# A change to a kernel

A Trainium2 kernel in raw Bass. Each change is traced through the code before it is run; then its result is given, and at the end why.

## The inputs

The reference program's inputs, by name, type and shape:

~~~text
x: float32 [32, 128, 512]
cond_1024: float32 [32, 512]
L0_cond_Wx: float32 [512, 2048]
L0_cond_Wh: float32 [512, 2048]
L0_cond_b: float32 [2048]
L1_cond_W_z: float32 [512, 512]
L1_cond_U_z: float32 [512, 512]
L1_cond_C_z: float32 [512, 512]
L1_cond_b_z: float32 [512]
L1_cond_W_r: float32 [512, 512]
L1_cond_U_r: float32 [512, 512]
L1_cond_C_r: float32 [512, 512]
L1_cond_b_r: float32 [512]
L1_cond_W: float32 [512, 512]
L1_cond_U: float32 [512, 512]
L1_cond_C: float32 [512, 512]
L1_cond_b: float32 [512]
~~~

## The kernel

This version passes the check below.

~~~python
import concourse.bass as bass
from concourse import mybir
from contextlib import ExitStack
def lstm_then_gru(nc, x, cond, wx, wh, b0, w_z, u_z, c_z, b_z, w_r, u_r, c_r, b_r, w_h, u_h, c_h, b_h, out):
    f32 = mybir.dt.float32
    f16 = mybir.dt.float16
    i32 = mybir.dt.int32
    ALU = mybir.AluOpType
    ACT = mybir.ActivationFunctionType
    AX = mybir.AxisListType
    B, T, D = x.shape
    P = 128
    K = D // P
    J = P // B
    GL, GG = 4, 3
    U = 8
    LAG = 2
    F = 8
    Q = 4
    NG = T // Q
    HI, LO = 0, 1
    PASSES = [(HI, HI), (HI, LO), (LO, HI)]
    NS = 6
    SLAB = 2048
    assert T % U == 0 and J == K == 4 and U == 2 * Q and F == 2 * Q
    EXPONENT = 0x7F800000
    TOP = 14
    DOWN = 32
    LEAST = 2.0 ** (-2 * (16 + DOWN))
    HALF_BITS = float((129 + 2 * DOWN) << 22)
    def inverse_bits(n):
        return float((2 * 127 + n) << 23)
    def natural(a, t):
        return a[:, t:t + Q, :].rearrange("b t (k j p) -> j b (t k) p", k=K, j=J)
    with ExitStack() as ctx:
        def sbuf(name, shape, dt=f32):
            return ctx.enter_context(nc.sbuf_tensor(name, shape, dt))
        def psum(name, shape, dt=f32):
            return ctx.enter_context(nc.psum_tensor(name, shape, dt))
        def sem(name):
            return ctx.enter_context(nc.semaphore(name))
        wx2 = sbuf("wx2", [P, 2, K, GL * D], f16)
        wh2 = sbuf("wh2", [P, 2, K, GL * D], f16)
        w12 = sbuf("w12", [P, 2, K, GG, D], f16)
        u12 = sbuf("u12", [P, 2, K, GG, D], f16)
        stage = sbuf("stage", [P, NS, SLAB])
        sums = sbuf("sums", [P, 2 * K + 2 * GG])
        raw = sbuf("raw", [P, 3])
        ones = sbuf("ones", [P, P])
        names = ["a_wx", "a_wh", "a_w", "a_u", "dummy", "larger", "inv_larger"]
        cols = sbuf("cols", [P, len(names)])
        col = {name: cols[:, n:n + 1] for n, name in enumerate(names)}
        powers = sbuf("powers", [P, 4])
        factors = sbuf("factors", [P, 4])
        undo = sbuf("undo", [P, 2])
        base = sbuf("base", [P, 2, 3])
        sc = sbuf("sc", [P, 2, 6])
        def a_x(r): return sc[:, r, 0:1]
        def a_h(r): return sc[:, r, 1:2]
        def r_l(r): return sc[:, r, 2:3]
        def a_y(r): return sc[:, r, 3:4]
        def a_g(r): return sc[:, r, 4:5]
        def r_g(r): return sc[:, r, 5:6]
        term0 = sbuf("term0", [P, GL, P])
        term1 = sbuf("term1", [P, GG * P])
        x_nat = sbuf("x_nat", [P, 2, Q * P])
        xT = sbuf("xT", [P, 2, Q * P])
        x2T = sbuf("x2T", [P, 2, 2, Q * P], f16)
        gates = sbuf("gates", [P, GL * P])
        ifo = gates[:, 0:3 * P]
        tg_cell = sbuf("tg_cell", [P, 2 * P])
        cell = tg_cell[:, P:2 * P]
        ig_fc = sbuf("ig_fc", [P, 2 * P])
        tanh_c = sbuf("tanh_c", [P, P])
        h_nat = sbuf("h_nat", [P, P])
        hT = sbuf("hT", [P, 2, P])
        h2T = sbuf("h2T", [P, 2, P], f16)
        h0T = sbuf("h0T", [P, P])
        yT = sbuf("yT", [P, Q, P])
        y_scaled = sbuf("y_scaled", [P, 2, P])
        y2T = sbuf("y2T", [P, Q, 2, P], f16)
        zr = sbuf("zr", [P, 2 * P])
        rg = sbuf("rg", [P, P])
        rgT = sbuf("rgT", [P, P])
        rg2T = sbuf("rg2T", [P, 2, P], f16)
        rg_f32 = sbuf("rg_f32", [P, P])
        keep = sbuf("keep", [P, P])
        cand = sbuf("cand", [P, P])
        zc = sbuf("zc", [P, P])
        g_nat = sbuf("g_nat", [P, P])
        gT = sbuf("gT", [P, 2, P])
        g2T = sbuf("g2T", [P, 2, P], f16)
        g_f32 = sbuf("g_f32", [P, P])
        oT = sbuf("oT", [P, 2, Q, P])
        o_nat = sbuf("o_nat", [P, 2, Q * P])
        ps_l = [psum(f"ps_l{n}", [P, GL * P]) for n in range(2)]
        ps_g = [psum(f"ps_g{n}", [P, GL * P]) for n in range(2)]
        ps_c = psum("ps_c", [P, GL * P])
        ps_bound = psum("ps_bound", [P, GL * P])
        ps_squares = psum("ps_squares", [P, GL * P])
        h0_in = sem("h0_in")
        x_in = [sem(f"x_in{n}") for n in range(2)]
        wx_in = [sem(f"wx_in{k}") for k in range(K)]
        wh_in = [sem(f"wh_in{k}") for k in range(K)]
        w1_in = [sem(f"w1_in{g}") for g in range(GG)]
        u1_in = [sem(f"u1_in{g}") for g in range(GG)]
        c1_in = [sem(f"c1_in{g}") for g in range(GG)]
        bias0_in = sem("bias0_in")
        bias1_in = sem("bias1_in")
        out_done = [sem(f"out_done{n}") for n in range(2)]
        zeroed = sem("zeroed")
        table_up = sem("table_up")
        wx_squares, wh_squares, w1_squares, u1_squares = (sem(f"{n}_squares") for n in ("wx", "wh", "w1", "u1"))
        squares_ps = sem("squares_ps")
        link_done = sem("link_done")
        wx_scale, wh_scale, w1_scale, u1_scale = (sem(f"{n}_scale") for n in ("wx", "wh", "w1", "u1"))
        wx_hi, wh_hi, w1_hi, u1_hi = (sem(f"{n}_hi") for n in ("wx", "wh", "w1", "u1"))
        wx_split, wh_split, w1_split, u1_split = (sem(f"{n}_split") for n in ("wx", "wh", "w1", "u1"))
        h0T_done = sem("h0T_done")
        cond_ps = sem("cond_ps")
        raw_x = sem("raw_x")
        bound_ps = sem("bound_ps")
        base_done = sem("base_done")
        scl_done = sem("scl_done")
        scg_done = sem("scg_done")
        xT_done = sem("xT_done")
        x_hi = sem("x_hi")
        x_lo = sem("x_lo")
        gates_ps = sem("gates_ps")
        tg_sum = sem("tg_sum")
        ifo_sum = sem("ifo_sum")
        ifo_done = sem("ifo_done")
        ig_fc_done = sem("ig_fc_done")
        cell_done = sem("cell_done")
        tanh_c_done = sem("tanh_c_done")
        h_done = sem("h_done")
        hT_done = sem("hT_done")
        h_hi = sem("h_hi")
        h_lo = sem("h_lo")
        yT_done = sem("yT_done")
        y_scaled_done = sem("y_scaled_done")
        y_hi = sem("y_hi")
        y_lo = sem("y_lo")
        zr_ps = sem("zr_ps")
        zr_sum = sem("zr_sum")
        zr_done = sem("zr_done")
        rg_done = sem("rg_done")
        rgT_done = sem("rgT_done")
        rg_hi = sem("rg_hi")
        rg_lo = sem("rg_lo")
        keep_done = sem("keep_done")
        cand_ps = sem("cand_ps")
        cand_sum = sem("cand_sum")
        cand_done = sem("cand_done")
        zc_done = sem("zc_done")
        g_done = sem("g_done")
        gT_done = sem("gT_done")
        g_hi = sem("g_hi")
        g_lo = sem("g_lo")
        rg_f32_done = sem("rg_f32_done")
        g_f32_done = sem("g_f32_done")
        oT_done = sem("oT_done")
        o_done = sem("o_done")
        block = ctx.enter_context(nc.Block())
        T_SQUARES, T_SCALE, T_SPLIT = LAG, LAG + GG, LAG + GG + 1
        assert T_SPLIT + GG <= F + LAG
        def ticks(tick):
            for t in range(T + LAG):
                tick(t, t % U, t // U)
        def runs_lstm(t):
            return t < T
        def runs_gru(t):
            return t >= LAG
        def slab(n):
            return stage[:, n % NS, :]
        def rows(j):
            return slice(B * j, B * j + B)
        def by_gate(n):
            return slab(n).rearrange("p (k n) -> p k n", k=K)
        N_WX, N_WH, N_W, N_C, N_U = 0, K, 2 * K, 2 * K + GG, 2 * K + 2 * GG
        @block.sync
        def _(sp):
            for j in range(J):
                sp.dma_start(h_nat[rows(j), :].rearrange("b (k p) -> b k p", k=K), cond.rearrange("b (k j p) -> j b k p", k=K, j=J)[j]
                             ).then_inc(h0_in, 16)
            def load(t, r):
                for j in range(J):
                    sp.dma_start(x_nat[rows(j), r, :].rearrange("b (n p) -> b n p", p=B), natural(x, t)[j]
                                 ).then_inc(x_in[r], 16)
            def load_gate(n, w, done):
                sp.dma_start(by_gate(n), w.rearrange("(k p) n -> p k n", p=P)).then_inc(done, 16)
            load(0, 0)
            for k in range(K):
                sp.dma_start(slab(N_WX + k), wx[P * k:P * k + P, :]).then_inc(wx_in[k], 16)
            load(Q, 1)
            for k in range(K):
                if N_WH + k >= NS:
                    sp.wait_ge(wx_split, N_WH + k - NS + 1)
                sp.dma_start(slab(N_WH + k), wh[P * k:P * k + P, :]).then_inc(wh_in[k], 16)
            for g, w in enumerate((w_z, w_r, w_h)):
                if N_W + g - NS < K:
                    sp.wait_ge(wx_split, N_W + g - NS + 1)
                else:
                    sp.wait_ge(wh_split, N_W + g - NS - N_WH + 1)
                load_gate(N_W + g, w, w1_in[g])
            for g, w in enumerate((c_z, c_r, c_h)):
                sp.wait_ge(wh_split, N_C + g - NS - N_WH + 1)
                load_gate(N_C + g, w, c1_in[g])
            for g, w in enumerate((u_z, u_r, u_h)):
                sp.wait_ge(w1_split, N_U + g - NS - N_W + 1)
                load_gate(N_U + g, w, u1_in[g])
            def store(t, r, group):
                sp.wait_ge(o_done, group + 1)
                for j in range(J):
                    sp.dma_start(natural(out, t)[j], o_nat[rows(j), r, :].rearrange("b (n p) -> b n p", p=B)
                                 ).then_inc(out_done[r], 16)
            def tick(t, n, i):
                q, r = n % Q, n // Q
                group = 2 * i + r
                if q == 0 and (group + 2 < NG):
                    sp.wait_ge(xT_done, group + 1)
                    load(t + 2 * Q, r)
                if q == 1 and (t >= 2 * Q + 1):
                    store(t - (2 * Q + 1), r, group - 2)
            ticks(tick)
            store(T - Q, (NG - 1) % 2, NG - 1)
            for r in range(2):
                sp.wait_ge(out_done[r], 16 * J * (NG // 2 + 1))
        @block.gpsimd
        def _(pool):
            for r in range(2):
                pool.sem_inc(out_done[r], 16 * J)
            def add_out(s, m, group):
                pool.wait_ge(gT_done, s + 1)
                r, q = m // Q, m % Q
                if q == 0 and (s >= 2 * Q):
                    pool.wait_ge(o_done, group - 1)
                nc.gpsimd.tensor_tensor(oT[:, r, q, :], yT[:, q, :], gT[:, m % 2, :], ALU.add).then_inc(oT_done, 1)
            def tick(t, n, i):
                q, r = n % Q, n // Q
                group = 2 * i + r
                if t > LAG:
                    m = (n - LAG - 1) % U
                    add_out(t - LAG - 1, m, (t - LAG - 1) // Q)
                if runs_lstm(t):
                    pool.wait_ge(hT_done, t + 1)
                    if q == 0:
                        pool.wait_ge(xT_done, group + 1)
                    nc.gpsimd.tensor_tensor(yT[:, q, :], xT[:, r, P * q:P * q + P], hT[:, n % 2, :], ALU.add
                                            ).then_inc(yT_done, 1)
                    pool.wait_ge(yT_done, t + 1)
                    pool.wait_ge(scg_done, group + 1)
                    nc.gpsimd.tensor_scalar(y_scaled[:, n % 2, :], yT[:, q, :], a_y(r), None, ALU.mult
                                            ).then_inc(y_scaled_done, 1)
                    pool.wait_ge(y_hi, t + 1)
                    nc.gpsimd.tensor_tensor(y2T[:, q, LO, :], y_scaled[:, n % 2, :], y2T[:, q, HI, :], ALU.subtract
                                            ).then_inc(y_lo, 1)
            ticks(tick)
            add_out(T - 1, (T - 1) % U, NG - 1)
        @block.scalar
        def _(act):
            for j in range(J):
                act.dma_start(term0[rows(j), :, :].rearrange("b g (k p) -> b (g k) p", k=K),
                              b0.rearrange("(o n j p) -> j o n p", o=1, n=GL * K, j=J)[j].to_broadcast([B, GL * K, B])
                              ).then_inc(bias0_in, 16)
            for g, b in enumerate((b_z, b_r, b_h)):
                for j in range(J):
                    act.dma_start(term1[rows(j), P * g:P * g + P].rearrange("b (k p) -> b k p", k=K),
                                  b.rearrange("(o k j p) -> j o k p", o=1, k=K, j=J)[j].to_broadcast([B, K, B])
                                  ).then_inc(bias1_in, 16)
            act.wait_ge(zeroed, 1)
            nc.scalar.activation(col["dummy"], col["dummy"], ACT.Sigmoid).then_inc(table_up, 1)
            def total(w2, value, n, done):
                nc.scalar.activation(w2, value, ACT.Square, scale=2.0 ** -DOWN, accum_out=sums[:, n:n + 1]).then_inc(done, 1)
            def hi_part(w2, value, scale, done):
                nc.scalar.mul(w2, value, scale).then_inc(done, 1)
            for k in range(K):
                act.wait_ge(wx_in[k], 16)
                total(wx2[:, LO, k, :], slab(N_WX + k), k, wx_squares)
            act.wait_ge(wx_scale, 1)
            hi_part(wx2[:, HI, 1, :], slab(N_WX + 1), col["a_wx"], wx_hi)
            hi_part(wx2[:, HI, 2, :], slab(N_WX + 2), col["a_wx"], wx_hi)
            act.wait_ge(wh_in[0], 16)
            total(wh2[:, LO, 0, :], slab(N_WH), K, wh_squares)
            hi_part(wx2[:, HI, 3, :], slab(N_WX + 3), col["a_wx"], wx_hi)
            for k in range(1, K):
                act.wait_ge(wh_in[k], 16)
                total(wh2[:, LO, k, :], slab(N_WH + k), K + k, wh_squares)
            act.wait_ge(wh_scale, 1)
            act.wait_ge(scl_done, 1)
            act.wait_ge(xT_done, 1)
            nc.scalar.mul(x2T[:, 0, HI, :], xT[:, 0, :], a_x(0)).then_inc(x_hi, 1)
            for k in range(1, K):
                hi_part(wh2[:, HI, k, :], slab(N_WH + k), col["a_wh"], wh_hi)
            for g in range(GG):
                act.wait_ge(w1_in[g], 16)
                total(w12[:, LO, :, g, :], by_gate(N_W + g), 2 * K + g, w1_squares)
            def tick(t, n, i):
                s, q, r = t - LAG, n % Q, n // Q
                group = 2 * i + r
                if runs_lstm(t):
                    act.wait_ge(tg_sum, t + 1)
                    nc.scalar.activation(tg_cell[:, 0:P], gates[:, 3 * P:4 * P], ACT.Tanh)
                    act.wait_ge(ifo_sum, t + 1)
                    nc.scalar.activation(ifo, ifo, ACT.Sigmoid).then_inc(ifo_done, 1)
                if runs_gru(t):
                    act.wait_ge(zr_sum, s + 1)
                    nc.scalar.activation(zr[:], zr[:], ACT.Sigmoid).then_inc(zr_done, 1)
                if runs_lstm(t):
                    act.wait_ge(cell_done, t + 2)
                    nc.scalar.activation(tanh_c[:], cell, ACT.Tanh).then_inc(tanh_c_done, 1)
                    if t == 0:
                        act.wait_ge(w1_scale, 1)
                        for g in range(GG):
                            hi_part(w12[:, HI, :, g, :], by_gate(N_W + g), col["a_w"], w1_hi)
                    act.wait_ge(y_scaled_done, t + 1)
                    if t >= Q:
                        act.wait_ge(zr_ps, t - Q + 1)
                    nc.scalar.copy(y2T[:, q, HI, :], y_scaled[:, n % 2, :]).then_inc(y_hi, 1)
                if q == 1 and (group + 1 < NG):
                    act.wait_ge(xT_done, group + 2)
                    act.wait_ge(scl_done, group + 2)
                    if t >= Q:
                        act.wait_ge(gates_ps, t - 1)
                    nc.scalar.mul(x2T[:, 1 - r, HI, :], xT[:, 1 - r, :], a_x(1 - r)).then_inc(x_hi, 1)
                if runs_gru(t):
                    act.wait_ge(cand_sum, s + 1)
                    nc.scalar.activation(cand[:], cand[:], ACT.Tanh).then_inc(cand_done, 1)
                if T_SQUARES <= t < T_SQUARES + GG:
                    g = t - T_SQUARES
                    act.wait_ge(u1_in[g], 16)
                    total(u12[:, LO, :, g, :], by_gate(N_U + g), 2 * K + GG + g, u1_squares)
                if T_SCALE <= t < T_SCALE + GG:
                    g = t - T_SCALE
                    act.wait_ge(u1_scale, 1)
                    hi_part(u12[:, HI, :, g, :], by_gate(N_U + g), col["a_u"], u1_hi)
            ticks(tick)
        @block.vector
        def _(dve):
            nc.vector.memset(col["dummy"], 0.0).then_inc(zeroed, 1)
            nc.vector.memset(ones[:], 1.0).then_inc(zeroed, 1)
            nc.vector.memset(cell, 0.0).then_inc(cell_done, 1)
            nc.vector.memset(g_nat[:], 0.0).then_inc(g_done, 1)
            links = [0]
            def link(instruction):
                links[0] += 1
                instruction.then_inc(link_done, 1)
                dve.wait_ge(link_done, links[0])
            def inverse(to, of, n):
                return nc.vector.tensor_scalar(to.bitcast(i32), of.bitcast(i32), -1.0, inverse_bits(n), ALU.mult, ALU.add)
            def power(to, of):
                return nc.vector.tensor_scalar(to.bitcast(i32), of.bitcast(i32), EXPONENT, None, ALU.bitwise_and)
            def weight_scale(n, first, count, name, done):
                dve.wait_ge(squares_ps, n + 1)
                to = powers[:, n:n + 1]
                link(nc.vector.tensor_reduce(to, ps_squares[:, first:first + count], AX.X, ALU.add))
                link(nc.vector.tensor_scalar(to, to, LEAST, None, ALU.max))
                link(power(to, to))
                link(nc.vector.tensor_scalar(to.bitcast(i32), to.bitcast(i32), 0.5, HALF_BITS, ALU.mult, ALU.add))
                link(power(to, to))
                inverse(col[name], to, TOP).then_inc(done, 1)
                dve.wait_ge(done, 1)
            def common(n, w):
                link(nc.vector.tensor_tensor(col["larger"], powers[:, n:n + 1], powers[:, n + 1:n + 2], ALU.max))
                link(inverse(col["inv_larger"], col["larger"], 0))
                nc.vector.tensor_scalar(undo[:, w:w + 1], col["larger"], 2.0 ** (-2 * TOP), None, ALU.mult)
                link(nc.vector.tensor_scalar(factors[:, n:n + 2], powers[:, n:n + 2], col["inv_larger"], None, ALU.mult))
            def hi_part(hi, value, scale):
                return nc.vector.tensor_scalar(hi, value, scale, None, ALU.mult)
            def lo_part(lo, value, scale, hi):
                return nc.vector.scalar_tensor_tensor(lo, value, scale, hi, ALU.mult, ALU.subtract)
            def undone(to, ps, scale, term):
                return nc.vector.scalar_tensor_tensor(to, ps, scale, term, ALU.mult, ALU.add)
            def lstm_scales(r, group):
                dve.wait_ge(bound_ps, max(group + 1, 2))
                t0, t1, a = (base[:, r, c:c + 1] for c in range(3))
                nc.vector.tensor_scalar(t0, ps_bound[:, r:r + 1], 1.0, None, ALU.add).then_inc(base_done, 1)
                dve.wait_ge(base_done, 3 * group + 1)
                power(t1, t0).then_inc(base_done, 1)
                dve.wait_ge(base_done, 3 * group + 2)
                inverse(a, t1, TOP).then_inc(base_done, 1)
                dve.wait_ge(base_done, 3 * group + 3)
                nc.vector.tensor_scalar(sc[:, r, 0:2], factors[:, 0:2], a, None, ALU.mult)
                nc.vector.tensor_scalar(sc[:, r, 2:3], undo[:, 0:1], t1, None, ALU.mult).then_inc(scl_done, 1)
            def gru_scales(r, group):
                if group < F // Q:
                    nc.vector.tensor_scalar(a_y(r), base[:, r, 2:3], 1.0, None, ALU.mult)
                    link(nc.vector.tensor_scalar(r_g(r), powers[:, 2:3], base[:, r, 1:2], 2.0 ** (-2 * TOP), ALU.mult, ALU.mult))
                    inverse(a_g(r), r_g(r), 0).then_inc(scg_done, 1)
                else:
                    nc.vector.tensor_scalar(sc[:, r, 3:5], factors[:, 2:4], base[:, r, 2:3], None, ALU.mult)
                    nc.vector.tensor_scalar(r_g(r), undo[:, 1:2], base[:, r, 1:2], None, ALU.mult).then_inc(scg_done, 1)
            def largest(r):
                nc.vector.tensor_reduce(raw[:, r:r + 1], x_nat[:, r, :], AX.X, ALU.max, apply_absolute_value=True
                                        ).then_inc(raw_x, 1)
            def turn(r):
                nc.vector.transpose(xT[:, r, :], x_nat[:, r, :]).then_inc(xT_done, 1)
            dve.wait_ge(h0_in, 16 * J)
            link(nc.vector.tensor_reduce(raw[:, 2:3], h_nat[:], AX.X, ALU.max, apply_absolute_value=True))
            nc.vector.transpose(h0T[:], h_nat[:]).then_inc(h0T_done, 1)
            dve.wait_ge(x_in[0], 16 * J)
            link(nc.vector.tensor_reduce(raw[:, 0:1], x_nat[:, 0, :], AX.X, ALU.max, apply_absolute_value=True))
            nc.vector.tensor_tensor(raw[:, 0:1], raw[:, 0:1], raw[:, 2:3], ALU.max).then_inc(raw_x, 1)
            turn(0)
            weight_scale(0, 0, K, "a_wx", wx_scale)
            for k in range(K):
                if k == 0:
                    link(hi_part(wx2[:, HI, k, :], slab(N_WX + k), col["a_wx"]))
                else:
                    dve.wait_ge(wx_hi, k)
                lo_part(wx2[:, LO, k, :], slab(N_WX + k), col["a_wx"], wx2[:, HI, k, :]).then_inc(wx_split, 1)
            dve.wait_ge(x_in[1], 16 * J)
            largest(1)
            weight_scale(1, K, K, "a_wh", wh_scale)
            common(0, 0)
            lstm_scales(0, 0)
            dve.wait_ge(scl_done, 1)
            dve.wait_ge(h0T_done, 1)
            hi_part(h2T[:, HI, :], h0T[:], a_h(0)).then_inc(h_hi, 1)
            dve.wait_ge(h_hi, 1)
            lo_part(h2T[:, LO, :], h0T[:], a_h(0), h2T[:, HI, :]).then_inc(h_lo, 1)
            dve.wait_ge(x_hi, 1)
            lo_part(x2T[:, 0, LO, :], xT[:, 0, :], a_x(0), x2T[:, 0, HI, :]).then_inc(x_lo, 1)
            for k in range(K):
                if k == 0:
                    link(hi_part(wh2[:, HI, k, :], slab(N_WH + k), col["a_wh"]))
                else:
                    dve.wait_ge(wh_hi, k)
                lo_part(wh2[:, LO, k, :], slab(N_WH + k), col["a_wh"], wh2[:, HI, k, :]).then_inc(wh_split, 1)
            def split_w(g):
                dve.wait_ge(w1_hi, g + 1)
                lo_part(w12[:, LO, :, g, :], by_gate(N_W + g), col["a_w"], w12[:, HI, :, g, :]).then_inc(w1_split, 1)
            def split_u(g):
                dve.wait_ge(u1_hi, g + 1)
                lo_part(u12[:, LO, :, g, :], by_gate(N_U + g), col["a_u"], u12[:, HI, :, g, :]).then_inc(u1_split, 1)
            dve.wait_ge(bias0_in, 16 * J)
            def after_sums(t):
                if t == 0:
                    weight_scale(2, 2 * K, GG, "a_w", w1_scale)
                    gru_scales(0, 0)
                if t == 1:
                    split_w(2)
                if t == LAG:
                    dve.wait_ge(bias1_in, 16 * GG * J)
                    dve.wait_ge(cond_ps, 1)
                    link(nc.vector.tensor_tensor(term1[:], ps_c[:, 0:GG * P], term1[:], ALU.add))
            def after_state(t):
                if t == 0:
                    split_w(0)
                    split_w(1)
            def after_splits(t):
                if t == T_SCALE:
                    weight_scale(3, 2 * K + GG, GG, "a_u", u1_scale)
                    common(2, 1)
                if T_SPLIT <= t < T_SPLIT + GG:
                    split_u(t - T_SPLIT)
            def turn_out(r, group):
                dve.wait_ge(oT_done, Q * group + Q)
                nc.vector.transpose(o_nat[:, r, :], oT[:, r].rearrange("p t c -> p (t c)")).then_inc(o_done, 1)
            def tick(t, n, i):
                s, q, r = t - LAG, n % Q, n // Q
                group = 2 * i + r
                m = (n - LAG) % U
                r_s = m // Q
                r_h = (n + 1) % U // Q
                r_n = (m + 1) % U // Q
                lstm, gru = runs_lstm(t), runs_gru(t)
                if lstm:
                    if q == 0:
                        dve.wait_ge(scl_done, group + 1)
                    dve.wait_ge(gates_ps, t + 1)
                    undone(gates[:, 3 * P:4 * P], ps_l[n % 2][:, 3 * P:4 * P], r_l(r), term0[:, 3, :]).then_inc(tg_sum, 1)
                    undone(ifo, ps_l[n % 2][:, 0:3 * P], r_l(r), term0[:, 0:3, :].rearrange("p g c -> p (g c)")
                           ).then_inc(ifo_sum, 1)
                after_sums(t)
                if gru:
                    if m % Q == 0:
                        dve.wait_ge(scg_done, (group if m // Q == r else group - 1) + 1)
                    dve.wait_ge(zr_ps, s + 1)
                    undone(zr[:], ps_g[n % 2][:, 0:2 * P], r_g(r_s), term1[:, 0:2 * P]).then_inc(zr_sum, 1)
                if lstm:
                    dve.wait_ge(ifo_done, t + 1)
                    dve.wait_ge(cell_done, t + 1)
                    nc.vector.tensor_tensor(ig_fc[:], gates[:, 0:2 * P], tg_cell[:], ALU.mult).then_inc(ig_fc_done, 1)
                    dve.wait_ge(ig_fc_done, t + 1)
                    nc.vector.tensor_tensor(cell, ig_fc[:, 0:P], ig_fc[:, P:2 * P], ALU.add).then_inc(cell_done, 1)
                if gru:
                    dve.wait_ge(zr_done, s + 1)
                    dve.wait_ge(g_done, s + 1)
                    if s > 0:
                        nc.vector.tensor_tensor(rg[:], zr[:, P:2 * P], g_nat[:], ALU.mult).then_inc(rg_done, 1)
                        dve.wait_ge(rg_done, s)
                        nc.vector.transpose(rgT[:], rg[:]).then_inc(rgT_done, 1)
                        dve.wait_ge(rgT_done, s)
                    if 0 < s < F:
                        nc.vector.tensor_scalar(rg_f32[:], rgT[:], a_g(r_s), None, ALU.mult).then_inc(rg_f32_done, 1)
                    if s >= F:
                        hi_part(rg2T[:, HI, :], rgT[:], a_g(r_s)).then_inc(rg_hi, 1)
                        dve.wait_ge(rg_hi, s - F + 1)
                        lo_part(rg2T[:, LO, :], rgT[:], a_g(r_s), rg2T[:, HI, :]).then_inc(rg_lo, 1)
                if lstm:
                    dve.wait_ge(tanh_c_done, t + 1)
                    nc.vector.tensor_tensor(h_nat[:], gates[:, 2 * P:3 * P], tanh_c[:], ALU.mult).then_inc(h_done, 1)
                    dve.wait_ge(h_done, t + 1)
                    if t >= 2:
                        dve.wait_ge(yT_done, t - 1)
                    nc.vector.transpose(hT[:, n % 2, :], h_nat[:]).then_inc(hT_done, 1)
                if lstm and t != T - 1:
                    if (n + 1) % Q == 0:
                        dve.wait_ge(scl_done, group + 2)
                    dve.wait_ge(hT_done, t + 1)
                    hi_part(h2T[:, HI, :], hT[:, n % 2, :], a_h(r_h)).then_inc(h_hi, 1)
                    dve.wait_ge(h_hi, t + 2)
                    lo_part(h2T[:, LO, :], hT[:, n % 2, :], a_h(r_h), h2T[:, HI, :]).then_inc(h_lo, 1)
                after_state(t)
                if gru:
                    nc.vector.scalar_tensor_tensor(keep[:], zr[:, 0:P], 1.0, g_nat[:], ALU.subtract, ALU.mult
                                                   ).then_inc(keep_done, 1)
                after_splits(t)
                if q == 0 and group + 1 < NG:
                    if t >= Q:
                        dve.wait_ge(yT_done, t)
                    turn(1 - r)
                    lstm_scales(1 - r, group + 1)
                if q == 1 and (t >= 2 * Q + 1):
                    dve.wait_ge(out_done[r], 16 * J * i)
                    turn_out(r, group - 2)
                if q == 2 and (group + 1 < NG):
                    dve.wait_ge(x_hi, group + 2)
                    lo_part(x2T[:, 1 - r, LO, :], xT[:, 1 - r, :], a_x(1 - r), x2T[:, 1 - r, HI, :]).then_inc(x_lo, 1)
                    if t >= 2 * Q:
                        dve.wait_ge(cand_sum, t - 2)
                    gru_scales(1 - r, group + 1)
                if q == 3 and (group + 2 < NG):
                    dve.wait_ge(x_in[r], 16 * J * (i + 2))
                    largest(r)
                if gru:
                    if s > 0:
                        dve.wait_ge(cand_ps, s)
                    undone(cand[:], ps_g[n % 2][:, 2 * P:3 * P], r_g(r_s), term1[:, 2 * P:3 * P]).then_inc(cand_sum, 1)
                    dve.wait_ge(cand_done, s + 1)
                    nc.vector.tensor_tensor(zc[:], zr[:, 0:P], cand[:], ALU.mult).then_inc(zc_done, 1)
                    dve.wait_ge(zc_done, s + 1)
                    dve.wait_ge(keep_done, s + 1)
                    nc.vector.tensor_tensor(g_nat[:], zc[:], keep[:], ALU.subtract).then_inc(g_done, 1)
                    dve.wait_ge(g_done, s + 2)
                    if t >= LAG + 2:
                        dve.wait_ge(oT_done, s - 1)
                    nc.vector.transpose(gT[:, n % 2, :], g_nat[:]).then_inc(gT_done, 1)
                    if t != T + LAG - 1:
                        dve.wait_ge(gT_done, s + 1)
                        if (m + 1) % Q == 0:
                            dve.wait_ge(scg_done, (group if (m + 1) % U // Q == r else group + 1) + 1)
                        if s + 1 < F:
                            nc.vector.tensor_scalar(g_f32[:], gT[:, n % 2, :], a_g(r_n), None, ALU.mult
                                                    ).then_inc(g_f32_done, 1)
                        else:
                            hi_part(g2T[:, HI, :], gT[:, n % 2, :], a_g(r_n)).then_inc(g_hi, 1)
                            dve.wait_ge(g_hi, s + 2 - F)
                            lo_part(g2T[:, LO, :], gT[:, n % 2, :], a_g(r_n), g2T[:, HI, :]).then_inc(g_lo, 1)
            ticks(tick)
            dve.wait_ge(out_done[(NG - 1) % 2], 16 * J * (NG // 2))
            turn_out((NG - 1) % 2, NG - 1)
        @block.tensor
        def _(pe):
            by_pass = [(a, b, k) for a, b in PASSES for k in range(K)]
            by_chunk = [(a, b, k) for k in range(K) for a, b in PASSES]
            def product(bank, c0, c1, moving, still, first, last, opens, closes, steps=by_pass):
                for a, b, k in steps[first:last]:
                    for j in range(J):
                        mm = nc.tensor.matmul(bank[B * j:B * j + B, c0:c1].rearrange("p (n c) -> p n c", c=B),
                                              still(a, k), moving(b, k, j),
                                              start=opens and (a, b, k) == steps[0],
                                              stop=closes and (a, b, k) == steps[-1], skip_group_check=True)
                return mm
            def as_split(bank, moving, still, split, opens, closes):
                for k in range(K):
                    pe.wait_ge(split, k + 1)
                    mm = product(bank, 0, GL * P, moving, still, 3 * k, 3 * k + 3, opens, closes, by_chunk)
                return mm
            def wx_of(b, k, j):
                return wx2[:, b, k, :].rearrange("p (n j c) -> p j n c", j=J, c=B)[:, j]
            def wh_of(b, k, j):
                return wh2[:, b, k, :].rearrange("p (n j c) -> p j n c", j=J, c=B)[:, j]
            def w_of(b, k, j):
                return w12[:, b, k, :, :].rearrange("p g (n j c) -> p j (g n) c", j=J, c=B)[:, j]
            def u_of(g0, g1):
                return lambda b, k, j: u12[:, b, k, g0:g1, :].rearrange("p g (n j c) -> p j (g n) c", j=J, c=B)[:, j]
            def x_of(r, q):
                return lambda a, k: x2T[:, r, a, P * q + B * k:P * q + B * k + B]
            def y_of(q):
                return lambda a, k: y2T[:, q, a, B * k:B * k + B]
            def state_of(s2T):
                return lambda a, k: s2T[:, a, B * k:B * k + B]
            HALF, WAIT = 6, 8
            END = len(by_pass)
            def bound(r, group):
                pe.wait_ge(raw_x, group + 1)
                nc.tensor.matmul(ps_bound[:, r:r + 1], ones[:], raw[:, r:r + 1], start=True, stop=True).then_inc(bound_ps, 1)
            def squares(done, first, count):
                pe.wait_ge(done, count)
                nc.tensor.matmul(ps_squares[:, first:first + count], ones[:], sums[:, first:first + count],
                                 start=True, stop=True).then_inc(squares_ps, 1)
            def as_loaded(bank, gates_of, state, closes):
                for g in gates_of:
                    for k in range(K):
                        for j in range(J):
                            mm = nc.tensor.matmul(bank[rows(j), P * g:P * g + P].rearrange("p (n c) -> p n c", c=B),
                                                  state[:, B * k:B * k + B],
                                                  by_gate(N_U + g)[:, k, :].rearrange("p (n j c) -> p j n c", j=J, c=B)[:, j],
                                                  start=False, stop=closes and (g, k) == (gates_of[-1], K - 1),
                                                  skip_group_check=True)
                return mm
            pe.wait_ge(zeroed, 2)
            bound(0, 0)
            squares(wx_squares, 0, K)
            bound(1, 1)
            squares(wh_squares, K, K)
            pe.wait_ge(x_lo, 1)
            as_split(ps_l[0], wx_of, x_of(0, 0), wx_split, True, False)
            def tick(t, n, i):
                s, q, r = t - LAG, n % Q, n // Q
                group = 2 * i + r
                lstm, gru = runs_lstm(t), runs_gru(t)
                if lstm:
                    if t == 0:
                        pe.wait_ge(h_lo, 1)
                        done = as_split(ps_l[0], wh_of, state_of(h2T), wh_split, False, True)
                    else:
                        pe.wait_ge(h_hi, t + 1)
                        product(ps_l[n % 2], 0, GL * P, wh_of, state_of(h2T), 0, WAIT, False, False)
                        pe.wait_ge(h_lo, t + 1)
                        done = product(ps_l[n % 2], 0, GL * P, wh_of, state_of(h2T), WAIT, END, False, True)
                    done.then_inc(gates_ps, 1)
                if t == 0:
                    squares(w1_squares, 2 * K, GG)
                if t == T_SCALE:
                    squares(u1_squares, 2 * K + GG, GG)
                recurs = gru and s > 0
                if recurs and s < F:
                    if s == 1:
                        for g in range(GG):
                            pe.wait_ge(u1_in[g], 16)
                    pe.wait_ge(g_f32_done, s)
                    as_loaded(ps_g[n % 2], (0, 1), g_f32, True).then_inc(zr_ps, 1)
                elif recurs:
                    if s == F:
                        pe.wait_ge(u1_split, GG)
                    pe.wait_ge(g_hi, s - F + 1)
                    product(ps_g[n % 2], 0, 2 * P, u_of(0, 2), state_of(g2T), 0, WAIT, False, False)
                    pe.wait_ge(g_lo, s - F + 1)
                    product(ps_g[n % 2], 0, 2 * P, u_of(0, 2), state_of(g2T), WAIT, END, False, True).then_inc(zr_ps, 1)
                if lstm and t != T - 1:
                    if t >= 1:
                        pe.wait_ge(ifo_sum, t)
                    if q == Q - 1:
                        pe.wait_ge(x_lo, group + 2)
                    product(ps_l[(n + 1) % 2], 0, GL * P, wx_of, x_of((n + 1) % U // Q, (n + 1) % Q), 0, END, True, False)
                if t == 1:
                    pe.wait_ge(h0T_done, 1)
                    for g in range(GG):
                        pe.wait_ge(c1_in[g], 16)
                    for g in range(GG):
                        for k in range(K):
                            for j in range(J):
                                mm = nc.tensor.matmul(ps_c[rows(j), P * g:P * g + P].rearrange("p (n c) -> p n c", c=B),
                                                      h0T[:, B * k:B * k + B],
                                                      by_gate(N_C + g)[:, k, :].rearrange("p (n j c) -> p j n c", j=J, c=B)[:, j],
                                                      start=(g == 0 and k == 0), stop=(g == GG - 1 and k == K - 1),
                                                      skip_group_check=True)
                    mm.then_inc(cond_ps, 1)
                if q == 0 and 0 < group < NG - 1:
                    bound(1 - r, group + 1)
                ahead = 1 <= t <= T
                m = (n - 1) % U
                if ahead:
                    if t == 1:
                        pe.wait_ge(w1_split, GG)
                    pe.wait_ge(y_hi, t)
                    if t >= 3:
                        pe.wait_ge(cand_sum, t - 2)
                    product(ps_g[(n + 1) % 2], 0, GG * P, w_of, y_of(m % Q), 0, HALF, True, False)
                if recurs and s < F:
                    pe.wait_ge(rg_f32_done, s)
                    as_loaded(ps_g[n % 2], (2,), rg_f32, True).then_inc(cand_ps, 1)
                elif recurs:
                    pe.wait_ge(rg_hi, s - F + 1)
                    product(ps_g[n % 2], 2 * P, 3 * P, u_of(2, 3), state_of(rg2T), 0, WAIT, False, False)
                    pe.wait_ge(rg_lo, s - F + 1)
                    product(ps_g[n % 2], 2 * P, 3 * P, u_of(2, 3), state_of(rg2T), WAIT, END, False, True
                            ).then_inc(cand_ps, 1)
                if ahead:
                    pe.wait_ge(y_lo, t)
                    done = product(ps_g[(n + 1) % 2], 0, GG * P, w_of, y_of(m % Q), HALF, END, False, t == 1)
                    if t == 1:
                        done.then_inc(zr_ps, 1)
            ticks(tick)
_INS = ['x', 'cond_1024', 'L0_cond_Wx', 'L0_cond_Wh', 'L0_cond_b',
        'L1_cond_W_z', 'L1_cond_U_z', 'L1_cond_C_z', 'L1_cond_b_z',
        'L1_cond_W_r', 'L1_cond_U_r', 'L1_cond_C_r', 'L1_cond_b_r',
        'L1_cond_W', 'L1_cond_U', 'L1_cond_C', 'L1_cond_b']
def kernel(**inputs):
    import numpy as _np
    import concourse.bacc as _bacc
    from concourse import mybir as _mybir
    from concourse.bass_utils import run_bass_kernel_spmd as _run
    nc = _bacc.Bacc("TRN2", target_bir_lowering=False, num_devices=1)
    arrays, args = {}, []
    for name in _INS:
        a = _np.ascontiguousarray(inputs[name])
        arrays[f"in_{name}_dram"] = a
        args.append(nc.dram_tensor(f"in_{name}_dram", a.shape, _mybir.dt.from_np(a.dtype), kind="ExternalInput").ap())
    shape = inputs['x'].shape
    out = nc.dram_tensor("out_0_dram", shape, _mybir.dt.float32, kind="ExternalOutput").ap()
    lstm_then_gru(nc, *args, out)
    r = _run(nc, [arrays], core_ids=[0])
    return r.results[0]["out_0_dram"]
~~~

## The check

Each version is built for the chip and then run in the instruction-level simulator with its race detector on. The run must end, and the outputs must be finite and agree with the reference within bounds. A version can fail by a data race, a semaphore race, a deadlock, NaN or inf, wrong values, a read of memory that it has not written, or a refusal by the build. The simulator fills memory that was never written with NaN and refuses most reads of bytes that still belong to an earlier tile.

## Change 1, to the kernel above

~~~diff
--- before.py
+++ after.py
@@ -14,7 +14,7 @@
     J = P // B
     GL, GG = 4, 3
     U = 8
-    LAG = 2
+    LAG = 1
     F = 8
     Q = 4
     NG = T // Q
@@ -220,8 +220,8 @@
                 if q == 0 and (group + 2 < NG):
                     sp.wait_ge(xT_done, group + 1)
                     load(t + 2 * Q, r)
-                if q == 1 and (t >= 2 * Q + 1):
-                    store(t - (2 * Q + 1), r, group - 2)
+                if q == 0 and (t >= 2 * Q):
+                    store(t - 2 * Q, r, group - 2)
             ticks(tick)
             store(T - Q, (NG - 1) % 2, NG - 1)
             for r in range(2):
@@ -303,12 +303,12 @@
                     nc.scalar.activation(tg_cell[:, 0:P], gates[:, 3 * P:4 * P], ACT.Tanh)
                     act.wait_ge(ifo_sum, t + 1)
                     nc.scalar.activation(ifo, ifo, ACT.Sigmoid).then_inc(ifo_done, 1)
+                    act.wait_ge(cell_done, t + 2)
+                    nc.scalar.activation(tanh_c[:], cell, ACT.Tanh).then_inc(tanh_c_done, 1)
                 if runs_gru(t):
                     act.wait_ge(zr_sum, s + 1)
                     nc.scalar.activation(zr[:], zr[:], ACT.Sigmoid).then_inc(zr_done, 1)
                 if runs_lstm(t):
-                    act.wait_ge(cell_done, t + 2)
-                    nc.scalar.activation(tanh_c[:], cell, ACT.Tanh).then_inc(tanh_c_done, 1)
                     if t == 0:
                         act.wait_ge(w1_scale, 1)
                         for g in range(GG):
@@ -473,17 +473,24 @@
                     undone(ifo, ps_l[n % 2][:, 0:3 * P], r_l(r), term0[:, 0:3, :].rearrange("p g c -> p (g c)")
                            ).then_inc(ifo_sum, 1)
                 after_sums(t)
-                if gru:
-                    if m % Q == 0:
-                        dve.wait_ge(scg_done, (group if m // Q == r else group - 1) + 1)
-                    dve.wait_ge(zr_ps, s + 1)
-                    undone(zr[:], ps_g[n % 2][:, 0:2 * P], r_g(r_s), term1[:, 0:2 * P]).then_inc(zr_sum, 1)
                 if lstm:
                     dve.wait_ge(ifo_done, t + 1)
                     dve.wait_ge(cell_done, t + 1)
                     nc.vector.tensor_tensor(ig_fc[:], gates[:, 0:2 * P], tg_cell[:], ALU.mult).then_inc(ig_fc_done, 1)
                     dve.wait_ge(ig_fc_done, t + 1)
                     nc.vector.tensor_tensor(cell, ig_fc[:, 0:P], ig_fc[:, P:2 * P], ALU.add).then_inc(cell_done, 1)
+                if gru:
+                    if m % Q == 0:
+                        dve.wait_ge(scg_done, (group if m // Q == r else group - 1) + 1)
+                    dve.wait_ge(zr_ps, s + 1)
+                    undone(zr[:], ps_g[s % 2][:, 0:2 * P], r_g(r_s), term1[:, 0:2 * P]).then_inc(zr_sum, 1)
+                if lstm:
+                    dve.wait_ge(tanh_c_done, t + 1)
+                    nc.vector.tensor_tensor(h_nat[:], gates[:, 2 * P:3 * P], tanh_c[:], ALU.mult).then_inc(h_done, 1)
+                    dve.wait_ge(h_done, t + 1)
+                    if t >= 2:
+                        dve.wait_ge(yT_done, t - 1)
+                    nc.vector.transpose(hT[:, n % 2, :], h_nat[:]).then_inc(hT_done, 1)
                 if gru:
                     dve.wait_ge(zr_done, s + 1)
                     dve.wait_ge(g_done, s + 1)
@@ -498,13 +505,6 @@
                         hi_part(rg2T[:, HI, :], rgT[:], a_g(r_s)).then_inc(rg_hi, 1)
                         dve.wait_ge(rg_hi, s - F + 1)
                         lo_part(rg2T[:, LO, :], rgT[:], a_g(r_s), rg2T[:, HI, :]).then_inc(rg_lo, 1)
-                if lstm:
-                    dve.wait_ge(tanh_c_done, t + 1)
-                    nc.vector.tensor_tensor(h_nat[:], gates[:, 2 * P:3 * P], tanh_c[:], ALU.mult).then_inc(h_done, 1)
-                    dve.wait_ge(h_done, t + 1)
-                    if t >= 2:
-                        dve.wait_ge(yT_done, t - 1)
-                    nc.vector.transpose(hT[:, n % 2, :], h_nat[:]).then_inc(hT_done, 1)
                 if lstm and t != T - 1:
                     if (n + 1) % Q == 0:
                         dve.wait_ge(scl_done, group + 2)
@@ -522,7 +522,7 @@
                         dve.wait_ge(yT_done, t)
                     turn(1 - r)
                     lstm_scales(1 - r, group + 1)
-                if q == 1 and (t >= 2 * Q + 1):
+                if q == 0 and (t >= 2 * Q):
                     dve.wait_ge(out_done[r], 16 * J * i)
                     turn_out(r, group - 2)
                 if q == 2 and (group + 1 < NG):
@@ -537,7 +537,7 @@
                 if gru:
                     if s > 0:
                         dve.wait_ge(cand_ps, s)
-                    undone(cand[:], ps_g[n % 2][:, 2 * P:3 * P], r_g(r_s), term1[:, 2 * P:3 * P]).then_inc(cand_sum, 1)
+                    undone(cand[:], ps_g[s % 2][:, 2 * P:3 * P], r_g(r_s), term1[:, 2 * P:3 * P]).then_inc(cand_sum, 1)
                     dve.wait_ge(cand_done, s + 1)
                     nc.vector.tensor_tensor(zc[:], zr[:, 0:P], cand[:], ALU.mult).then_inc(zc_done, 1)
                     dve.wait_ge(zc_done, s + 1)
@@ -546,18 +546,18 @@
                     dve.wait_ge(g_done, s + 2)
                     if t >= LAG + 2:
                         dve.wait_ge(oT_done, s - 1)
-                    nc.vector.transpose(gT[:, n % 2, :], g_nat[:]).then_inc(gT_done, 1)
+                    nc.vector.transpose(gT[:, s % 2, :], g_nat[:]).then_inc(gT_done, 1)
                     if t != T + LAG - 1:
                         dve.wait_ge(gT_done, s + 1)
                         if (m + 1) % Q == 0:
                             dve.wait_ge(scg_done, (group if (m + 1) % U // Q == r else group + 1) + 1)
                         if s + 1 < F:
-                            nc.vector.tensor_scalar(g_f32[:], gT[:, n % 2, :], a_g(r_n), None, ALU.mult
+                            nc.vector.tensor_scalar(g_f32[:], gT[:, s % 2, :], a_g(r_n), None, ALU.mult
                                                     ).then_inc(g_f32_done, 1)
                         else:
-                            hi_part(g2T[:, HI, :], gT[:, n % 2, :], a_g(r_n)).then_inc(g_hi, 1)
+                            hi_part(g2T[:, HI, :], gT[:, s % 2, :], a_g(r_n)).then_inc(g_hi, 1)
                             dve.wait_ge(g_hi, s + 2 - F)
-                            lo_part(g2T[:, LO, :], gT[:, n % 2, :], a_g(r_n), g2T[:, HI, :]).then_inc(g_lo, 1)
+                            lo_part(g2T[:, LO, :], gT[:, s % 2, :], a_g(r_n), g2T[:, HI, :]).then_inc(g_lo, 1)
             ticks(tick)
             dve.wait_ge(out_done[(NG - 1) % 2], 16 * J * (NG // 2))
             turn_out((NG - 1) % 2, NG - 1)
@@ -636,26 +636,6 @@
                     squares(w1_squares, 2 * K, GG)
                 if t == T_SCALE:
                     squares(u1_squares, 2 * K + GG, GG)
-                recurs = gru and s > 0
-                if recurs and s < F:
-                    if s == 1:
-                        for g in range(GG):
-                            pe.wait_ge(u1_in[g], 16)
-                    pe.wait_ge(g_f32_done, s)
-                    as_loaded(ps_g[n % 2], (0, 1), g_f32, True).then_inc(zr_ps, 1)
-                elif recurs:
-                    if s == F:
-                        pe.wait_ge(u1_split, GG)
-                    pe.wait_ge(g_hi, s - F + 1)
-                    product(ps_g[n % 2], 0, 2 * P, u_of(0, 2), state_of(g2T), 0, WAIT, False, False)
-                    pe.wait_ge(g_lo, s - F + 1)
-                    product(ps_g[n % 2], 0, 2 * P, u_of(0, 2), state_of(g2T), WAIT, END, False, True).then_inc(zr_ps, 1)
-                if lstm and t != T - 1:
-                    if t >= 1:
-                        pe.wait_ge(ifo_sum, t)
-                    if q == Q - 1:
-                        pe.wait_ge(x_lo, group + 2)
-                    product(ps_l[(n + 1) % 2], 0, GL * P, wx_of, x_of((n + 1) % U // Q, (n + 1) % Q), 0, END, True, False)
                 if t == 1:
                     pe.wait_ge(h0T_done, 1)
                     for g in range(GG):
@@ -669,8 +649,6 @@
                                                       start=(g == 0 and k == 0), stop=(g == GG - 1 and k == K - 1),
                                                       skip_group_check=True)
                     mm.then_inc(cond_ps, 1)
-                if q == 0 and 0 < group < NG - 1:
-                    bound(1 - r, group + 1)
                 ahead = 1 <= t <= T
                 m = (n - 1) % U
                 if ahead:
@@ -679,21 +657,43 @@
                     pe.wait_ge(y_hi, t)
                     if t >= 3:
                         pe.wait_ge(cand_sum, t - 2)
-                    product(ps_g[(n + 1) % 2], 0, GG * P, w_of, y_of(m % Q), 0, HALF, True, False)
+                    product(ps_g[(t - 1) % 2], 0, GG * P, w_of, y_of(m % Q), 0, HALF, True, False)
+                if ahead:
+                    pe.wait_ge(y_lo, t)
+                    done = product(ps_g[(t - 1) % 2], 0, GG * P, w_of, y_of(m % Q), HALF, END, False, t == 1)
+                    if t == 1:
+                        done.then_inc(zr_ps, 1)
+                recurs = gru and s > 0
+                if recurs and s < F:
+                    if s == 1:
+                        for g in range(GG):
+                            pe.wait_ge(u1_in[g], 16)
+                    pe.wait_ge(g_f32_done, s)
+                    as_loaded(ps_g[s % 2], (0, 1), g_f32, True).then_inc(zr_ps, 1)
+                elif recurs:
+                    if s == F:
+                        pe.wait_ge(u1_split, GG)
+                    pe.wait_ge(g_hi, s - F + 1)
+                    product(ps_g[s % 2], 0, 2 * P, u_of(0, 2), state_of(g2T), 0, WAIT, False, False)
+                    pe.wait_ge(g_lo, s - F + 1)
+                    product(ps_g[s % 2], 0, 2 * P, u_of(0, 2), state_of(g2T), WAIT, END, False, True).then_inc(zr_ps, 1)
+                if lstm and t != T - 1:
+                    if t >= 1:
+                        pe.wait_ge(ifo_sum, t)
+                    if q == Q - 1:
+                        pe.wait_ge(x_lo, group + 2)
+                    product(ps_l[(n + 1) % 2], 0, GL * P, wx_of, x_of((n + 1) % U // Q, (n + 1) % Q), 0, END, True, False)
+                if q == 0 and 0 < group < NG - 1:
+                    bound(1 - r, group + 1)
                 if recurs and s < F:
                     pe.wait_ge(rg_f32_done, s)
-                    as_loaded(ps_g[n % 2], (2,), rg_f32, True).then_inc(cand_ps, 1)
+                    as_loaded(ps_g[s % 2], (2,), rg_f32, True).then_inc(cand_ps, 1)
                 elif recurs:
                     pe.wait_ge(rg_hi, s - F + 1)
-                    product(ps_g[n % 2], 2 * P, 3 * P, u_of(2, 3), state_of(rg2T), 0, WAIT, False, False)
+                    product(ps_g[s % 2], 2 * P, 3 * P, u_of(2, 3), state_of(rg2T), 0, WAIT, False, False)
                     pe.wait_ge(rg_lo, s - F + 1)
-                    product(ps_g[n % 2], 2 * P, 3 * P, u_of(2, 3), state_of(rg2T), WAIT, END, False, True
+                    product(ps_g[s % 2], 2 * P, 3 * P, u_of(2, 3), state_of(rg2T), WAIT, END, False, True
                             ).then_inc(cand_ps, 1)
-                if ahead:
-                    pe.wait_ge(y_lo, t)
-                    done = product(ps_g[(n + 1) % 2], 0, GG * P, w_of, y_of(m % Q), HALF, END, False, t == 1)
-                    if t == 1:
-                        done.then_inc(zr_ps, 1)
             ticks(tick)
 _INS = ['x', 'cond_1024', 'L0_cond_Wx', 'L0_cond_Wh', 'L0_cond_b',
         'L1_cond_W_z', 'L1_cond_U_z', 'L1_cond_C_z', 'L1_cond_b_z',
~~~

### Trace

1. The diff, in order.
 - `LAG` goes from 2 to 1. This moves `T_SQUARES, T_SCALE, T_SPLIT`, `s = t - LAG`, `m`, the tick count and `add_out`.
 - The SP store moves to `q == 0`, `t >= 2 * Q` (`o_nat`, `out_done`).
 - ACT: tanh of `cell` now precedes the sigmoid of `zr`.
 - DVE: cell work precedes `zr`, and `h_nat`/`hT` precede `rg`. Banks become `ps_g[s % 2]` and slots become `gT[:, s % 2]`. `turn_out` moves to `q == 0`.
 - PE: the W·y product, both halves, moves ahead of the recurrent product into `ps_g[(t - 1) % 2]`. The `ps_l` product and `bound` still follow the zr product, and the rg product comes last.

2. Constants: `T_SQUARES, T_SCALE, T_SPLIT` = 1, 4, 5, and the assert asks 8 <= 9. ACT totals `u12` at ticks 1-3. PE runs `squares(u1_squares, ...)` at tick 4 after the gates. DVE runs `weight_scale(3, ...)` at tick 4 and ACT writes hi parts at ticks 4-6. `split_u` runs at 5, 6, 7, needing `u1_hi` 1, 2, 3 from ACT ticks 4, 5, 6. First use is s = 8, t = 9, behind `u1_split` 3. `factors[:, 2:4]` is written at tick 4 and first read by `gru_scales(0, 2)` at tick 6. The order holds.

3. Start: does `t == LAG` now deadlock DVE at tick 1? `after_sums(1)` runs `split_w(2)` first (w1_hi 3 comes from ACT tick 0), then waits `cond_ps` 1. PE tick 1 finishes its gates, waits `c1_in` and issues cond before `w1_split` 3. The C loads need `wh_split` 2..4, finished before the loop. The U loads need `w1_split` 1..3, and 3 is already issued. `term1` is linked before `zr` reads it. No cycle.

4. Parity of `ps_g`. Tick t has s = t-1 and PE writes W·y of step t-1 into `ps_g[(t-1)%2]`, which is `ps_g[s%2]`. For t = 1, 2, 3 the banks are 0, 1, 0. y comes from `m = (n-1)%U`, step t-1. The first pass opens with start=True, the rest accumulate, and both halves precede U with start=False. By the Trainium skill's PSUM page, start clears the has-written bits of the bank in the written quadrants. Could that wipe U's partial sum? No: W now finishes before any U product of the same step.

5. Bank reuse: at tick 3 PE waits `cand_sum` 1, which is step 0's last read of bank 0. At tick t, `cand_sum` t-2 is step t-3, the same parity. At t = T it is T-2, again the previous user. Tick 2 opens bank 1 for the first time.

6. Can PE write a bank while DVE reads zr from it? Matmuls finish in program order (Trainium skill, TensorE page), so `zr_ps` s+1 covers W and the zr product. The only later writes to that bank are the rg ones, behind `rg_f32_done` s or `rg_hi`. Those follow `zr_done`, hence the zr read. At s = 0, `zr_ps` 1 follows W's end and nothing else writes. DVE's cand read waits `cand_ps` s. Closed.

7. Cycle test, middle tick t = 12, s = 11, q = 0. PE: gates, `y_hi` 12 (ACT tick 11), `cand_sum` 10, `y_lo` 12, `g_hi` 4 and `g_lo` 4 (end of DVE tick 11), zr product, `ifo_sum` 12, `ps_l`, bound(0, 4), `rg_hi` 4. ACT: ifo, `cell_done` 14, tanh_c, `zr_sum` 12. DVE: gates, cell, `zr_ps` 12, zr, `tanh_c_done` 13, h, `zr_done` 12, rg, h2T, keep, then `lstm_scales` waits `bound_ps` 5. Does bound wait for something after that? It needs `raw_x` 5, from `largest` at tick 11, and sits before the rg wait. ACT's tanh before zr matches DVE's order. No ring.

8. WAR of operands. `g_f32`/`g2T` are rewritten at the end of tick t, after `zr_ps` s+1. `rg_f32`/`rg2T` are rewritten after the previous tick's `cand_ps`. `y2T[q]` is rewritten by ACT after `zr_ps` t-3, which is step t-4, and that increment now follows both W halves of that step. `h2T` is rewritten after `gates_ps` t+1. `hT` keeps its `yT_done` t-1 wait.

9. `gT` slot s%2: pool reads `m % 2` with m = (t-2)%8 for step t-2, the same parity. Rewriting needs `oT_done` s-1, which is add_out(s-2). At t = 3 that is 1, step 0. Pool tick 2 supplies it without needing anything from DVE tick 3.

10. Scale slots. Step s = 4g starts at t = 4g+1, where m//Q == r, so the wait is `scg_done` g+1. For `a_g(r_n)` at t = 4g, (m+1)%U//Q equals r, wait g+1, issued at tick 4g-2. `gru_scales(1-r, g+1)` at t = 4g+2 overwrites the slot of group g-1. Its last reader is step 4g-1 at tick 4g, whose cand_sum is 4g = t-2, exactly the wait from t = 8 on; at t = 6 DVE has already passed `cand_done` 4, which follows `cand_sum` 4. Pool's last `a_y` read at tick 4g-1 reaches DVE through y_hi, PE and zr_ps. Closed with no slack.

11. Outputs: at t = 8, i = 1, r = 0, `turn_out(0, 0)` waits `out_done[0]` 64 (pool's increment) and `oT_done` 4, given by pool tick 5. Pool's add_out(8) at tick 10 waits `o_done` 1, given at DVE tick 8. At t = T (n = 0) the pair handles group NG-2, with r = 0 and out_done 64*NG/2. The tail does NG-1 on slot 1. SP's final 64*(NG/2+1) matches NG/2 stores each plus the opening increment. SP puts its load before its store, so x_in for `largest` at q = 3 is not held back. `yT` holds 4 slots and step t-2 is still there at pool tick t.

12. Last tick T: `ahead` holds (t <= T), y_hi T comes from ACT tick T-1, s = T-1, and zr_ps reaches T. DVE skips the next-state part at t == T+LAG-1. Pool's add_out(T-2) is followed by add_out(T-1).

13. Forecast: no fault found. The riskiest access is PE opening `ps_g[(t - 1) % 2]` one tick earlier relative to its readers, closed by `pe.wait_ge(cand_sum, t - 2)`. The tightest after it is the `sc` rewrite at q == 2, closed from t = 8 on by DVE's `cand_sum` t-2.

Verdict before the run: it passes the check (chance of passing: 90 in 100).

### Result

The version passed the check. It also gave the right result on a Trainium2 chip.

## Why change 1 passed

A near version read memory that it had not written, or went out of bounds:

~~~text
RuntimeError: Attempt to read data for sbuf tensor gT (id: 45) accessed memory that's uninitialized
~~~

From that version to this one:

~~~diff
--- before.py
+++ after.py
@@ -221,6 +221,6 @@
                     sp.wait_ge(xT_done, group + 1)
                     load(t + 2 * Q, r)
-                if q == 1 and (t >= 2 * Q + 1):
-                    store(t - (2 * Q + 1), r, group - 2)
+                if q == 0 and (t >= 2 * Q):
+                    store(t - 2 * Q, r, group - 2)
             ticks(tick)
             store(T - Q, (NG - 1) % 2, NG - 1)
@@ -523,5 +523,5 @@
                     turn(1 - r)
                     lstm_scales(1 - r, group + 1)
-                if q == 1 and (t >= 2 * Q + 1):
+                if q == 0 and (t >= 2 * Q):
                     dve.wait_ge(out_done[r], 16 * J * i)
                     turn_out(r, group - 2)
@@ -547,5 +547,5 @@
                     if t >= LAG + 2:
                         dve.wait_ge(oT_done, s - 1)
-                    nc.vector.transpose(gT[:, n % 2, :], g_nat[:]).then_inc(gT_done, 1)
+                    nc.vector.transpose(gT[:, s % 2, :], g_nat[:]).then_inc(gT_done, 1)
                     if t != T + LAG - 1:
                         dve.wait_ge(gT_done, s + 1)
@@ -553,10 +553,10 @@
                             dve.wait_ge(scg_done, (group if (m + 1) % U // Q == r else group + 1) + 1)
                         if s + 1 < F:
-                            nc.vector.tensor_scalar(g_f32[:], gT[:, n % 2, :], a_g(r_n), None, ALU.mult
+                            nc.vector.tensor_scalar(g_f32[:], gT[:, s % 2, :], a_g(r_n), None, ALU.mult
                                                     ).then_inc(g_f32_done, 1)
                         else:
-                            hi_part(g2T[:, HI, :], gT[:, n % 2, :], a_g(r_n)).then_inc(g_hi, 1)
+                            hi_part(g2T[:, HI, :], gT[:, s % 2, :], a_g(r_n)).then_inc(g_hi, 1)
                             dve.wait_ge(g_hi, s + 2 - F)
-                            lo_part(g2T[:, LO, :], gT[:, n % 2, :], a_g(r_n), g2T[:, HI, :]).then_inc(g_lo, 1)
+                            lo_part(g2T[:, LO, :], gT[:, s % 2, :], a_g(r_n), g2T[:, HI, :]).then_inc(g_lo, 1)
             ticks(tick)
             dve.wait_ge(out_done[(NG - 1) % 2], 16 * J * (NG // 2))
~~~

The likeliest place to break is the slot of `gT`, shared by DVE and Pool. Pool reads `gT[:, m % 2, :]` with `m = (n - LAG - 1) % U`. Its step is t - LAG - 1, so the slot always has that step's parity. DVE produces step s in tick s + LAG. With `LAG = 2`, `n % 2` and `s % 2` agree; with `LAG = 1` they are opposite. `gT[:, s % 2, :]` restores the match: tick 1 writes step 0 to slot 0, and Pool reads slot 0 in tick 2 after `gT_done` 1.

The near version kept `n % 2`. Its first transpose, in tick 1, filled slot 1, while `add_out(0, ...)` read slot 0, which nothing had written. The message names `gT` as uninitialized, which fits exactly. It does not name the instruction, so the pair is likely, not stated. DVE's own readers of `gT` used the same `n % 2` as the write, so they were consistent there. The store and `turn_out` hunks do not touch `gT`.

The deciding rule comes from the code: producer and consumer must arrive at the same slot for the same step. The message shows the checker refusing the unwritten read. The `ps_g` banks follow the same rule, with `(t - 1) % 2` equal to `s % 2`.

The trace in hindsight. The forecast was right. Step 9 decided it: writer and Pool reader share the parity of the step, and `oT_done` s - 1 frees the slot. Step 4 makes the same check for `ps_g`.

Step 13 is false in "one tick earlier relative to its readers". PE opens the bank for step t - 1 in tick t in both versions. The DVE reads of that step move from tick t + 1 to tick t, and those of the previous user, step t - 3, from tick t - 1 to tick t - 2. The opening is therefore one tick later relative to either. The wait it names still closes the reuse.

Step 13 also ranks `ps_g` and `sc` as the tightest places, while the near run broke at `gT`. No doubt was left open.

To carry over. When a change alters the lag between pipeline stages by an odd number, recompute for every two-slot buffer whether writer and reader index it by the same step. Test it on the first step, where the other slot is still unwritten.
